# A change to a kernel

A Trainium2 kernel in raw Bass. Each change is traced through the code before it is run; then its result is given, and at the end why.

## The inputs

The reference program's inputs, by name, type and shape:

~~~text
x: float32 [4, 1024, 256]
ctx_768: float32 [4, 64, 192]
L0_xattn_Wq1: float32 [256, 1024]
L0_xattn_Wk1: float32 [256, 1024]
L0_xattn_Wv1: float32 [256, 1024]
L0_xattn_Wo1: float32 [1024, 256]
L0_xattn_bo1: float32 [256]
L0_xattn_Wq2: float32 [256, 1024]
L0_xattn_Wk2: float32 [192, 1024]
L0_xattn_Wv2: float32 [192, 1024]
L0_xattn_Wo2: float32 [1024, 256]
L0_xattn_bo2: float32 [256]
L0_xattn_Wp: float32 [256, 2048]
L0_xattn_bp: float32 [2048]
L0_xattn_W2: float32 [1024, 256]
L0_xattn_b2: float32 [256]
L0_xattn_g1: float32 [256]
L0_xattn_be1: float32 [256]
L0_xattn_g2: float32 [256]
L0_xattn_be2: float32 [256]
L0_xattn_g3: float32 [256]
L0_xattn_be3: float32 [256]
~~~

## The kernel

This version passes the check below. Parts that the changes do not touch are left out, as marked.

~~~python
from collections import namedtuple
from contextlib import ExitStack
import concourse.bass as bass
from concourse import mybir
from concourse.alu_op_type import AluOpType as ALU
F32 = mybir.dt.float32
F32R = mybir.dt.float32r
ACT = mybir.ActivationFunctionType
AX = mybir.AxisListType
PART = 128
BANK = 512
EPS = 1e-5
SEMAPHORES = """
    x_loaded0 x_loaded1 cols_loaded ctx_loaded wkv2_loaded0 wkv2_loaded1 wkv2_loaded2 wkv2_loaded3 wqk_loaded wv_loaded wq2_loaded wo2_loaded
    wo1_loaded rows_loaded bp_loaded keys2_stored values2_stored keys2_loaded values2_loaded wp_loaded w2_loaded
    xf_loaded0 xf_loaded1 xf_loaded2 xf_loaded3 x1_stored x2_stored y_stored
    const mask_made padded wqk_split wv_split ffn_split probs_added bias_added bias3_added scaled2 keys2_lo
# ... lines 18 to 24 stand in the diff
Semaphores = namedtuple("Semaphores", SEMAPHORES.split())
class Waits:
    def __init__(self, engine):
        self.engine, self.seen = engine, {}
    def wait_ge(self, semaphore, value):
        if self.seen.get(semaphore.name, 0) < value:
            self.engine.wait_ge(semaphore, value)
            self.seen[semaphore.name] = value
def numbered(keys):
    return {key: i + 1 for i, key in enumerate(keys)}
def block_kernel(nc, x, ctx, Wq1, Wk1, Wv1, Wo1, bo1, Wq2, Wk2, Wv2, Wo2, bo2, Wp, bp, W2, b2,
                 g1, be1, g2, be2, g3, be3, out):
    B, N, DIM = x.shape
# ... lines 38 to 45 left out
    KT = DIM // PART
    PAIRS = HEADS // 2
    TILES = N // PART
    CHUNKS = N // BANK
    TPC = BANK // PART
# ... lines 51 to 53 left out
    GROUPS_B = PAIRS // 4
    GROUPS = B * GROUPS_B
    BC = PAIRS * CHUNKS
    NC = B * BC
    PRING = PAIRS + 1
    ARING = 3
    NT = B * TILES
    ROUNDS = NC * TILES
    TERMS = ((0, 0), (0, 1), (1, 0))
    FIRST = ((0, 0),)
    stack = ExitStack()
    with stack:
# ... lines 66 to 69 left out
        def overlay(*specs):
            with ExitStack() as scope:
                return [scope.enter_context(nc.sbuf_tensor(n, [PART, *shape], dt)) for n, shape, dt in specs]
# ... lines 73 to 77 left out
        rows = sb("rows", [PART, 3, DIM])
        xres = sb("xres", [PART, 2, TILES, DIM])
        hT = sb("hT", [PART, 2, KT, N], F32R)
        xn = sb("xn", [PART, TPC, DIM])
# ... lines 82 to 94 left out
        (oT, pT, vT, acc, qk1, sums, qk0, shift, maxima, raw_qk, wqk, raw_v, wv, wo1) = overlay(
            ("oT", [PRING, N], F32),
            ("pT", [TILES, 2, BANK], F32),
            ("vT", [TILES, BANK], F32),
            ("acc", [ARING, 2, BANK], F32),
            ("qk1", [4, N], F32R),
            ("sums", [2, BANK], F32),
            ("qk0", [4, N], F32R),
            ("shift", [BANK], F32R),
            ("maxima", [PART], F32),
            ("raw_qk", [2, KT, PART], F32),
# ... lines 106 to 113 stand in the diff
            ("wq2T", [PAIRS, DIM], F32),
            ("oT_last", [N], F32),
            ("keys2", [B, KT, INNER], F32),
            ("kv2", [2, PAIRS, B * M], F32),
            ("wo2", [PAIRS, DIM], F32),
            ("ctx_sb", [2, CD], F32),
            ("ctxT", [2, B, M], F32))
        (values2,) = overlay(("values2", [B // 2, PAIRS, 2, DIM], F32))
        QF = 2 * FF // 4
        (wp0, wp1, wp2, wp3, _, crossB, valuesB_lo, turned_lo0, turned_lo1, w2, _, turned_lo2, _, valuesA, valuesA_lo, _,
         crossA, probs0, probs1, probs2, nmax2, lsum2, rsum2, _, turned0, turned1, turned2, valuesB) = overlay(
            *((f"wp{q}", [2, KT, 2, QF // 2], F32R) for q in range(4)),
            ("oT_rest", [N], F32),
            ("crossB", [2, KT, INNER], F32R),
            ("valuesB_lo", [PAIRS, DIM], F32R),
            *((f"turned_lo{n}", [PAIRS, PART], F32R) for n in range(2)),
            ("w2", [2, FT, DIM], F32R),
            ("acc_kept", [N], F32),
            ("turned_lo2", [PAIRS, PART], F32R),
            ("acc_rest", [N], F32),
            ("valuesA", [PAIRS, DIM], F32R),
            ("valuesA_lo", [PAIRS, DIM], F32R),
            ("sums_kept", [N], F32),
            ("crossA", [2, KT, INNER], F32R),
            *((f"probs{n}", [N], F32) for n in range(3)),
# ... lines 139 to 141 left out
            ("valuesB", [PAIRS, DIM], F32R))
        wp = (wp0, wp1, wp2, wp3)
        (wp0_in, wp1_in, wp2_in, wp3_in, _, w2_in) = overlay(
            *((f"wp{q}_in", [2, KT, 2, QF // 2], F32) for q in range(4)), ("before_w2", [9 * N], F32),
            ("w2_in", [2, FT, DIM], F32))
# ... lines 147 to 150 left out
        (_, uT0, _, uT1, _, gate, _, u_full) = overlay(
            ("wp_kept", [9 * N], F32),
            ("uT0", [2, FT, BANK], F32R),
            ("w2_kept", [7 * N], F32),
            ("uT1", [2, FT, BANK], F32R),
            ("crossA_kept", [N], F32),
            ("gate", [4, BANK], F32),
            ("probs_kept", [N + PART], F32),
            ("u_full", [3, BANK], F32))
        uT = (uT0, uT1)
        xf = xres[:, :, :, :].rearrange("p a (c t) n -> p (a c) t n", t=TPC)
        SC = [ps(f"score{i}", [PART, 2 * BANK]) for i in range(2)]
        FS = ps("first_score", [PART, 2 * BANK])
# ... lines 164 to 169 stand in the diff
        x2_dram = nc.dram_tensor("x_middle2", (NCH // 2, PART, TPC, DIM), F32, kind="Internal").ap()
        s = Semaphores(*(stack.enter_context(nc.semaphore(name)) for name in Semaphores._fields))
# ... lines 172 to 179 left out
        turn_of = {key: i for i, key in enumerate(TURNS)}
# ... lines 181 to 206 left out
        def weights_of(P):
            c = (P % PAIRS) * PART
            return slice(c, c + PART)
        CTX_BANKS = ("S0a", "S0b", "S1a", "S1b", "PV", "PJ")
        WQ2_BANKS = ("PV", "PJ", "S0a", "S0b")
        def fold_banks(n):
            return CTX_BANKS[2 * n % 6], CTX_BANKS[2 * n % 6 + 1]
        PASS_BANKS = (("T0", "T1"), ("PV", "PJ"))
# ... lines 215 to 220 left out
        def slot(C):
            P, c = divmod(C, CHUNKS)
            (b, n), D = divmod(C, BC), C // (4 * CHUNKS)
            jobs = [("max", C + 1, "T1")] if C + 1 < NC else []
# ... lines 225 to 232 stand in the diff
            jobs += [(*job, through[i % len(through)]) for i, job in enumerate(between)]
# ... lines 234 to 240 stand in the diff
            return jt
        @block.tensor
        def _(e):
            need = Waits(e)
            free = dict.fromkeys(banks, ((s.const, 0),))
            def bank_free(*names):
                for name in names:
                    for semaphore, value in free[name]:
                        need.wait_ge(semaphore, value)
            def turn_half(key, k, bank):
                need.wait_ge(*rows_there(key))
                need.wait_ge(s.const, 2)
                bank_free(bank)
# ... lines 254 to 257 left out
                free[bank] = ((s.hT_lo, turned_by(key, k)),)
            def turn_norm(key, through=("T0", "T1")):
                for k, bank in enumerate(through):
# ... lines 261 to 264 left out
            def context_turn():
                for a in range(2):
                    for k, rows_k in ((0, PART), (1, CREST)):
# ... lines 268 to 270 left out
                        bank_free(bank)
                        e.transpose(banks[bank][0:rows_k, 0:PART], ctx_sb[:, a, k * PART:k * PART + rows_k],
                                    ident[:, :]).then_inc(s.ctx_turned, 1)
                        free[bank] = ((s.ctx_copied, 2 * a + k + 1),)
# ... lines 275 to 298 left out
            def fold_keys(p):
# ... lines 300 to 309 left out
                for semaphore, bank in zip((s.keys2_v, s.keys2_a), fold_banks(p)):
                    free[bank] = ((semaphore, p + 1),)
# ... lines 312 to 325 left out
            def project_qk(P, u, bank="PJ"):
                kind, c = (1 if u < 2 else 0), u % 2
# ... lines 328 to 337 left out
            def project_v(D, jt, bank="PJ"):
                need.wait_ge(s.wv_split, 2 * (D + 1))
# ... lines 340 to 345 left out
                last.then_inc(s.v_projected, 1)
# ... lines 347 to 366 left out
            def score(R, part, head):
                C, jt = R // TILES, R % TILES
# ... lines 369 to 379 left out
                else:
# ... lines 381 to 383 left out
                    free[f"S{R % 2}" + "ab"[head]] = ((s.exponential, R + 1),)
            def attend(R):
                C, jt = R // TILES, R % TILES
                D, p = C // (4 * CHUNKS), C // CHUNKS % 4
                need.wait_ge(s.v_copied, TILES * D + jt + 1)
                need.wait_ge(s.exponential, R + 1)
                bank = "S0a" if C + 1 < NC else "PV"
                if jt == 0:
                    bank_free(bank)
                for head in range(2):
                    c0 = p * PART + head * DH
                    last = e.matmul(banks[bank][head * DH:(head + 1) * DH, :], vT[:, v_slot(D, jt), c0:c0 + DH],
                                    pT[:, jt, head, :], start=(jt == 0), stop=(jt == TILES - 1))
                last.then_inc(s.attended, 1)
                if jt == TILES - 1:
                    free[bank] = ((s.oT_written, C + 1),)
            def sum_keys(C, bank="PJ"):
                need.wait_ge(s.probs_added, (TILES - 1) * (C + 1))
                need.wait_ge(s.const, 5)
                bank_free(bank)
                for head in range(2):
                    last = e.matmul(banks[bank][head * DH:(head + 1) * DH, :], ones[:, :], acc[:, C % ARING, head, :],
                                    start=True, stop=True)
                last.then_inc(s.summed, 1)
                free[bank] = ((s.sum_copied, C + 1),)
            def sum_two(C, bank):
                need.wait_ge(s.probs_added, (TILES - 1) * (C + 2))
                need.wait_ge(s.const, 5)
                bank_free(bank)
                for o in range(2):
                    for head in range(2):
                        g = 2 * o + head
                        last = e.matmul(banks[bank][g * DH // 2:(g + 1) * DH // 2, :], ones[:, 0:DH // 2],
# ... lines 417 to 429 stand in the diff
                for job in jobs:
                    if job[0] == "qk":
# ... lines 432 to 436 left out
                    elif job[0] == "out1":
                        out1(*job[1:])
                    else:
                        turn_half(*job[1:])
            def score2(i):
                j, half_n = i // TILES, i // TPC % 2
                for half in range(2):
# ... lines 444 to 450 left out
                    bank_free(bank)
                    for n, (h, w) in enumerate(TERMS):
                        for k in range(KT):
                            last = e.matmul(banks[bank], hT[:, h, k, i % TILES * PART:(i % TILES + 1) * PART],
                                            keys_hl[j % 2][:, w, k, half * BANK:(half + 1) * BANK],
                                            start=(n == k == 0), stop=(n == 2 and k == KT - 1))
                    last.then_inc(s.scored2, 1)
                free[f"S{i % 2}a"] = ((s.exp2_first, i + 1),)
                free[f"S{i % 2}b"] = ((s.soft_sub, i + 1),)
            def turn2(i):
                for half in range(2):
                    bank = f"T{half}"
                    need.wait_ge(s.scaled2, i + 1)
                    bank_free(bank)
# ... lines 465 to 470 left out
            def out2(i):
# ... lines 472 to 475 left out
                for n, (w, v) in enumerate(TERMS):
                    if w:
                        need.wait_ge(s.p2T_v, 2 * i + 2)
# ... lines 479 to 499 left out
            def ffn_down(c, j):
                bank = ("PV", "PJ")[j % 2]
                need.wait_ge(s.u_hi, FT * (c + 1))
                need.wait_ge(s.u_lo, FT * (c + 1))
# ... lines 504 to 530 left out
            for C in range(NC):
                for jt in range(TILES):
                    for part in range(len(TERMS) + 1):
                        for head in range(2):
                            score(TILES * C + jt, part, head)
                    if C + 1 < NC:
                        for head in range(2):
                            first_score(*next_part(C + 1, jt), head)
# ... lines 539 to 542 left out
                for jt in range(TILES):
                    attend(TILES * C + jt)
                whole_array(slot(C))
            for i in range(NT + 3):
# ... lines 547 to 551 left out
                    score2(i)
                if i % TPC in (2, 3) and i // TPC + 1 < NCH:
                    turn_half((2, i // TPC + 1), i % TPC - 2, ("PJ", "PV")[i % 2])
# ... lines 555 to 561 stand in the diff
                    turn_norm((3, 0), ("S0a", "S0b"))
            for c in range(NCH + 1):
                for f in range(FT):
# ... lines 565 to 571 left out
        def _(e):
# ... lines 573 to 588 left out
            def ln_rows(key, root, src, mv, rs, slots=range(TPC)):
                need.wait_ge(s.ln_rstd, root)
                need.wait_ge(s.ln_turned, KT * turn_of[key])
                for j in slots:
                    e.tensor_scalar(xn[:, j, :], src(j), mv[:, j, 0:1], rs[:, j:j + 1],
                                    ALU.subtract, ALU.mult).then_inc(s.ln_rows, 1)
# ... lines 595 to 606 left out
            def turn_half(key, k, bank):
                hi, lo = (hT[:, w, k, key[1] % 2 * BANK:(key[1] % 2 + 1) * BANK] for w in range(2))
# ... lines 609 to 617 left out
                e.tensor_tensor(lo, banks[bank], hi.bitcast(F32), ALU.subtract).then_inc(s.hT_lo, 1)
# ... lines 619 to 640 left out
            def split_qk(P, u, bank="PJ"):
                kind, c = (1 if u < 2 else 0), u % 2
                span = slice(c * BANK, (c + 1) * BANK)
                need.wait_ge(s.split_hi, qk_of[P, u])
                hi, lo = (qk[P % 2][:, 2 * kind + w, span] for w in range(2))
                e.scalar_tensor_tensor(lo, banks[bank], SCALE if kind == 0 else 1.0, hi.bitcast(F32),
                                       ALU.mult, ALU.subtract).then_inc(s.split_lo, 1)
# ... lines 648 to 663 left out
                                banks[bank][:, 0:PART].unsqueeze(1).to_broadcast([PART, TPC, PART]),
                                mask[:, :].unsqueeze(2).to_broadcast([PART, TPC, PART]), ALU.mult).then_inc(s.shift_in, 1)
            def invert_sums(C, halves=(0, 1)):
# ... lines 667 to 672 stand in the diff
                e.tensor_tensor(xres[:, b % 2, t, :], banks[bank][:, 0:DIM], xres[:, b % 2, t, :], ALU.add
                                ).then_inc(s.x1_added, 1)
                need.wait_ge(s.x1_added, TILES * b + t + 1)
                ln_stats(xres[:, b % 2, t, :], mv2[:, TILES * b + t, :], (2, TILES * b + t))
            def whole_array(jobs):
                for job in jobs:
                    if job[0] == "qk":
                        split_qk(*job[1:])
                    elif job[0] == "out1":
                        out1(*job[1:])
# ... lines 683 to 686 left out
            def split_keys(k, half):
                hi, lo = (keys_hl[0][:, w, k, half * BANK:(half + 1) * BANK] for w in range(2))
                need.wait_ge(s.keys2_hi, k + 1)
                last = e.tensor_tensor(lo, lo.bitcast(F32), hi.bitcast(F32), ALU.subtract)
                if half:
                    last.then_inc(s.keys2_lo_v, 1)
            def soften2(i):
                P3 = probs[i % 3][:, :].rearrange("p (h m) -> p h m", h=HEADS)
                need.wait_ge(s.exp2, i + 1)
                e.tensor_reduce(lsum2[:, i % 2, HA:], P3[:, HA:], AX.X, ALU.add).then_inc(s.soft_sum, 1)
                need.wait_ge(s.soft_sum, i + 1)
                need.wait_ge(s.scaled2, max(i - 1, 0))
                e.reciprocal(rsum2[:, i % 2, :], lsum2[:, i % 2, :]).then_inc(s.soft_inverse, 1)
            def exponential2(i):
# ... lines 701 to 704 left out
                if i >= 2:
                    need.wait_ge(s.exp2, i - 1)
                    need.wait_ge(s.soft_sub, i - 1)
                e.tensor_reduce(nm, s3, AX.X, ALU.max, negate=True).then_inc(s.soft_max, 1)
                if i % TPC in (2, 3) and i // TPC + 1 < NCH:
                    turn_half((2, i // TPC + 1), i % TPC - 2, ("PJ", "PV")[i % 2])
                need.wait_ge(s.soft_max, i + 1)
                need.wait_ge(s.turned2, 2 * (i - 2) if i >= 3 else 0)
                need.wait_ge(s.max_turned, NC)
                e.tensor_tensor(P3[:, HB:], s3[:, HB:], nm[:, HB:].unsqueeze(2).to_broadcast([PART, HB, M]), ALU.add
                                ).then_inc(s.soft_sub, 1)
            def turn2(i):
                need.wait_ge(s.attended, ROUNDS)
                need.wait_ge(s.summed, summed_by(NC - 1))
                need.wait_ge(s.out2_product, max(i - 2, 0))
                for half in range(2):
                    hi, lo = (part[:, 4 * half:4 * half + 4, :].rearrange("p j n -> p (j n)") for part in turned[i % 3])
                    need.wait_ge(s.p2T_a, 2 * i + half + 1)
                    e.tensor_tensor(lo, banks[f"T{half}"], hi.bitcast(F32), ALU.subtract).then_inc(s.p2T_v, 1)
            def out2(i):
# ... lines 725 to 727 left out
                e.tensor_tensor(rows_of, banks[("PJ", "PV")[i % 2]][:, 0:DIM], rows_of, ALU.add
                                ).then_inc(s.x2_added, 1)
                need.wait_ge(s.x2_added, i + 1)
                ln_stats(rows_of, mv3[:, i, :], (3, i))
            def ffn_up(c, f):
# ... lines 733 to 736 left out
                need.wait_ge(s.u_lo, i - 2 if i >= 3 else 0)
                e.scalar_tensor_tensor(u_full[:, i % 3, :], banks[("S0b", "S1b")[f % 2]], bp_col[:, f:f + 1],
                                       gate[:, i % 4, :], ALU.add, ALU.mult).then_inc(s.gated, 1)
                need.wait_ge(s.u_hi, i + 1)
                need.wait_ge(s.gated, i + 1)
                need.wait_ge(s.down_product, TPC * (c - 1) if c >= 2 else 0)
                e.tensor_tensor(uT[c % 2][:, 1, f, :], u_full[:, i % 3, :], uT[c % 2][:, 0, f, :].bitcast(F32),
                                ALU.subtract).then_inc(s.u_lo, 1)
            def ffn_down(c, j):
                need.wait_ge(s.down_product, TPC * c + j + 1)
                need.wait_ge(s.bias3_added, c + 1)
                e.tensor_tensor(xf[:, c % 4, j, :], banks[("PV", "PJ")[j % 2]][:, 0:DIM], xf[:, c % 4, j, :],
                                ALU.add).then_inc(s.y_added, 1)
# ... lines 750 to 772 left out
            for C in range(NC):
                b, n = divmod(C, BC)
# ... lines 775 to 777 left out
                            row_max(*next_part(C + 1, i), head)
                    gather_max(C + 1)
                if C == NC - 1:
# ... lines 781 to 786 stand in the diff
                    stats1(b + 1, 2 * (n - 5))
                    stats1(b + 1, 2 * (n - 5) + 1)
                if n == BC - 6:
# ... lines 790 to 799 left out
            for i in range(NT + 3):
# ... lines 801 to 810 left out
                if i < TILES:
                    out1(B - 1, i, last_out1(i))
# ... lines 813 to 838 left out
        def _(e):
# ... lines 840 to 864 left out
            def hT_free(key):
                norm, i = key
                if norm == 1 and i >= CHUNKS:
                    b = i // CHUNKS
                    need.wait_ge(s.qk_projected, qk_of[PAIRS * b - 1, 2 + i % CHUNKS])
                    need.wait_ge(s.v_projected, GROUPS_B * TILES * b)
                elif norm == 2 and i < CHUNKS:
                    need.wait_ge(s.qk_projected, qk_of[PAIRS * B - 1, 2 + i])
                    need.wait_ge(s.v_projected, GROUPS * TILES)
# ... lines 874 to 893 left out
            def context_product(n):
                need.wait_ge(s.ctx_product, n + 1)
                e.copy(kv2[:, n // PAIRS, n % PAIRS, :], banks[CTX_BANKS[n % 6]][:, 0:B * M]).then_inc(s.kv2_a, 1)
# ... lines 897 to 907 left out
            def fold_values(n):
                half, b2 = divmod(n, B // 2)
                need.wait_ge(s.values2_product, n + 1)
                need.wait_ge(s.keys2_product, PAIRS)
                for head, bank in enumerate(fold_banks(n % 2)):
                    e.copy(values2[:, b2, 2 * half:2 * half + 2, head, :],
                           banks[bank].rearrange("p (o n) -> p o n", o=2)).then_inc(s.values2_a, 1)
            def split_qk(P, u, bank="PJ"):
                kind, c = (1 if u < 2 else 0), u % 2
# ... lines 917 to 919 left out
                e.activation(qk[P % 2][:, 2 * kind, c * BANK:(c + 1) * BANK], banks[bank], ACT.Copy,
                             scale=SCALE if kind == 0 else 1.0).then_inc(s.split_hi, 1)
            def copy_v(D, jt, bank="PJ"):
                n = TILES * D + jt
                need.wait_ge(s.v_projected, n + 1)
                need.wait_ge(s.values2_product, PAIRS // 2 * (B // 2))
                if D:
                    need.wait_ge(s.attended, (4 * CHUNKS * D - 1) * TILES + jt + 1)
                e.copy(vT[:, v_slot(D, jt), :], banks[bank]).then_inc(s.v_copied, 1)
            def exponential(R):
                jt = R % TILES
                need.wait_ge(s.scored, 2 * R + 2)
                need.wait_ge(s.keys2_stored, 16)
                if R >= TILES:
                    need.wait_ge(s.attended, R - TILES + 1)
                    need.wait_ge(s.probs_added, (TILES - 1) * (R // TILES - 1) + max(jt, 1))
                e.activation(pT[:, jt].rearrange("p h n -> p (h n)"), SC[R % 2][:, :], ACT.Exp
                             ).then_inc(s.exponential, 1)
            def write_oT(C):
                P, c = C // CHUNKS, C % CHUNKS
                need.wait_ge(s.attended, TILES * (C + 1))
                need.wait_ge(s.values2_stored, 16)
                if P >= PRING:
# ... lines 943 to 948 stand in the diff
                e.copy(sums[:, C % 2, :], banks[bank]).then_inc(s.sum_copied, 1)
            def copy_two(C, bank):
                need.wait_ge(s.summed, summed_by(C))
                for o in range(2):
                    need.wait_ge(s.oT_scaled, max(C + o - 1, 0))
                    for r in range(4):
                        g = 2 * o + r // 2
                        last = e.copy(sums[r * DH // 2:(r + 1) * DH // 2, o, :],
                                      banks[bank][g * DH // 2:(g + 1) * DH // 2, :])
                    last.then_inc(s.sum_copied, 1)
            def whole_array(jobs):
                for job in jobs:
# ... lines 961 to 966 left out
            def split_keys(j, k):
                hi, lo = (keys_hl[j % 2][:, w, k, :] for w in range(2))
                need.wait_ge(s.keys2_loaded, 16 * (j + 1))
                e.copy(hi, lo.bitcast(F32)).then_inc(s.keys2_hi, 1)
            def split_values(j, half):
                hi, lo = (part[:, 4 * half:4 * half + 4, :] for part in values[j % 2])
                need.wait_ge(s.values2_loaded, 32 * (j + 1))
                if j == 1:
                    need.wait_ge(s.out1_product, NT)
                e.copy(hi, lo.bitcast(F32)).then_inc(s.values2_hi, 1)
            def exponential2(i):
# ... lines 978 to 980 left out
                need.wait_ge(s.soft_max, i + 1)
# ... lines 982 to 984 left out
                need.wait_ge(s.soft_inverse, max(i - 1, 0))
# ... lines 986 to 989 left out
                need.wait_ge(s.soft_sub, i + 1)
                e.activation(probs[i % 3][:, BANK:], probs[i % 3][:, BANK:], ACT.Exp).then_inc(s.exp2, 1)
# ... lines 992 to 997 left out
            def ffn_up(c, f):
# ... lines 999 to 1002 left out
                need.wait_ge(s.gated, i - 3 if i >= 4 else 0)
                e.activation(gate[:, i % 4, :], banks[("S0a", "S1a")[f % 2]], ACT.Gelu,
                             bias=bp_col[:, FT + f:FT + f + 1]).then_inc(s.gelu, 1)
                need.wait_ge(s.gated, i + 1)
                need.wait_ge(s.down_product, TPC * (c - 1) if c >= 2 else 0)
                e.copy(uT[c % 2][:, 0, f, :], u_full[:, i % 3, :]).then_inc(s.u_hi, 1)
# ... lines 1009 to 1032 left out
            for C in range(NC):
                b, n = divmod(C, BC)
                norm_chunk = norm1 if b + 1 < B else norm2
                for jt in range(TILES):
                    exponential(TILES * C + jt)
                if n == BC - 7 and b + 1 < B:
                    ln_root(mv1[:, :, 1], (1, b + 1), (1, TILES * (b + 2) - 1))
                if n == BC - 7 and b + 1 == B:
                    ln_root(mv2[:, 0:NT - TILES, 1], (2, 0), (2, NT - TILES - 1))
                if n == BC - 7:
                    fetch_table(ACT.Exp, 2 + b)
                if n in (BC - 5, BC - 3):
                    norm_chunk(next_norm(b, int(n == BC - 3))[1])
                if C == NC - 2:
                    for k in range(KT):
                        split_keys(0, k)
                if C == NC - 1:
# ... lines 1050 to 1057 stand in the diff
                if i % TPC in (2, 3) and i // TPC + 1 < NCH:
                    turn_half((2, i // TPC + 1), i % TPC - 2, ("PJ", "PV")[i % 2])
                if i < NT:
# ... lines 1061 to 1082 left out
        def _(e):
            need = Waits(e)
            def split_weights(raw, hi, lo, semaphore, n):
                e.tensor_scalar(hi, raw, 1.0, 1.0, ALU.mult, ALU.mult).then_inc(semaphore, 1)
                need.wait_ge(semaphore, 2 * n + 1)
                e.tensor_tensor(lo, raw, hi.bitcast(F32), ALU.subtract).then_inc(semaphore, 1)
            def split_wqk(P):
                flat = "p i k n -> p (i k n)"
                need.wait_ge(s.wqk_loaded, 32 * (P + 1))
                need.wait_ge(s.qk_projected, 4 * (P - 1) if P >= 2 else 0)
                split_weights(raw_qk[:, :, :, :].rearrange(flat), wqk[:, P % 2, 0].rearrange(flat),
                              wqk[:, P % 2, 1].rearrange(flat), s.wqk_split, P)
            def split_wv(D):
# ... lines 1096 to 1101 stand in the diff
                b, t0 = i // CHUNKS, i % CHUNKS * TPC
                for t in range(t0, t0 + TPC):
                    need.wait_ge(*rows_there((1, i)))
# ... lines 1105 to 1112 left out
            def add_bias3(i):
                need.wait_ge(*rows_there((3, i)))
                need.wait_ge(s.rows_loaded, 48)
                e.tensor_tensor(xf[:, i % 4], xf[:, i % 4], rows[:, 2:3, :].to_broadcast([PART, TPC, DIM]), ALU.add
                                ).then_inc(s.bias3_added, 1)
            def add_probs(R):
                C, jt = R // TILES, R % TILES
                total = acc[:, C % ARING]
                need.wait_ge(s.exponential, R + 1)
                if jt == 1:
                    need.wait_ge(s.summed, summed_by(C - ARING) if C >= ARING else 0)
                    e.tensor_tensor(total, pT[:, jt - 1], pT[:, jt], ALU.add).then_inc(s.probs_added, 1)
                else:
                    need.wait_ge(s.probs_added, (TILES - 1) * C + jt - 1)
                    e.tensor_tensor(total, total, pT[:, jt], ALU.add).then_inc(s.probs_added, 1)
            def scale_oT(C):
                there = oT[:, C // CHUNKS % PRING, C % CHUNKS * BANK:(C % CHUNKS + 1) * BANK]
# ... lines 1130 to 1135 stand in the diff
                e.tensor_tensor(P3, P3, rsum2[:, i % 2, :].unsqueeze(2).to_broadcast([PART, HEADS, M]), ALU.mult
                                ).then_inc(s.scaled2, 1)
            def split_keys(j, k, half):
                hi, lo = (keys_hl[j % 2][:, w, k, half * BANK:(half + 1) * BANK] for w in range(2))
                need.wait_ge(s.keys2_hi, KT * j + k + 1)
                last = e.tensor_tensor(lo, lo.bitcast(F32), hi.bitcast(F32), ALU.subtract)
                if half:
                    last.then_inc(s.keys2_lo, 1)
            def split_values(j, half):
                hi, lo = (part[:, 4 * half:4 * half + 4, :] for part in values[j % 2])
                need.wait_ge(s.values2_hi, 2 * j + half + 1)
                e.tensor_tensor(lo, lo.bitcast(F32), hi.bitcast(F32), ALU.subtract).then_inc(s.values2_lo, 1)
            def split_ffn(n):
# ... lines 1149 to 1151 left out
                if n % 2:
                    part = slice(q * f4, (q + 1) * f4)
# ... lines 1154 to 1178 left out
            for C in range(NC):
                (P, c), (b, n) = divmod(C, CHUNKS), divmod(C, BC)
# ... lines 1181 to 1184 left out
                if C % (4 * CHUNKS) == 3 and C // (4 * CHUNKS) + 1 < GROUPS:
                    split_wv(C // (4 * CHUNKS) + 1)
                if b + 1 < B and n in (BC - 4, BC - 2):
# ... lines 1188 to 1193 stand in the diff
                if i == 3:
                    scale_oT(NC - 1)
                if 0 <= i - 1 < NT:
# ... lines 1197 to 1211 left out
        def _(e):
# ... lines 1213 to 1215 left out
            def load_wqk(P):
                need.wait_ge(s.wqk_split, 2 * P)
                for i, w in enumerate((Wq1, Wk1)):
                    e.dma_start(raw_qk[:, i], w.rearrange("(k p) n -> p k n", p=PART)[:, :, weights_of(P)]
                                ).then_inc(s.wqk_loaded, 16)
            def load_wv(D):
                c = D % GROUPS_B * BANK
                need.wait_ge(s.wv_split, 2 * D)
                e.dma_start(raw_v[:, :, :], Wv1.rearrange("(k p) n -> p k n", p=PART)[:, :, c:c + BANK]
# ... lines 1225 to 1229 left out
            def load_values2(j):
                b2, half = divmod(ORDER[j], 2)
                need.wait_ge(s.values2_stored, 16)
# ... lines 1233 to 1243 left out
            for i, w in enumerate((Wk2, Wv2)):
                for half in range(2):
                    part = slice(half * INNER // 2, (half + 1) * INNER // 2)
                    there = wkv2_loaded[2 * i + half]
                    e.dma_start(wkv2[:, i, 0, part], w[0:PART, part]).then_inc(there, 16)
                    e.dma_start(wkv2[0:CREST, i, 1, part], w[PART:CD, part]).then_inc(there, 16)
# ... lines 1250 to 1253 left out
            for i, v in enumerate((g1, be1, g2, be2, g3, be3)):
# ... lines 1255 to 1257 left out
            load_wv(0)
            for i, v in enumerate((bo1, bo2, b2)):
# ... lines 1260 to 1266 stand in the diff
            need.wait_ge(s.keys2_v, PAIRS)
            e.dma_start(keys2_dram, keys2[:, :, :, :].rearrange("p b k n -> p b (k n)")).then_inc(s.keys2_stored, 16)
            need.wait_ge(s.values2_a, PAIRS * (B // 2))
            e.dma_start(values2_dram, values2[:, :, :, :, :]).then_inc(s.values2_stored, 16)
            load_x(1)
            for P in range(B * PAIRS):
                if P % 4 == 0 and P // 4 + 1 < GROUPS:
                    load_wv(P // 4 + 1)
# ... lines 1275 to 1280 stand in the diff
                    need.wait_ge(s.x1_stored, 16 * b)
                    need.wait_ge(s.ln_agg, stat_of[2, TILES * b - 1])
                    if b + 1 < B:
                        load_x(b + 1)
# ... lines 1285 to 1290 stand in the diff
            need.wait_ge(s.max_turned, NC)
            load_values2(0)
            need.wait_ge(s.attended, ROUNDS)
            need.wait_ge(s.probs_added, (TILES - 1) * NC)
            load_keys2(1)
            load_values2(1)
            need.wait_ge(s.out1_product, NT)
# ... lines 1298 to 1303 left out
            for i in range(NCH // 2):
                need.wait_ge(s.x2_added, TPC * (i + 1))
# ... lines 1306 to 1315 left out
            for i in range(NCH):
                b, t0 = ORDER[FORDER[i] // CHUNKS], FORDER[i] % CHUNKS * TPC
                pieces = [slice(0, TPC)] if i + 1 < NCH else [slice(j, j + 1) for j in range(TPC)]
                for part in pieces:
                    need.wait_ge(s.y_added, TPC * i + part.stop)
                    e.dma_start(out[b, (t0 + part.start) * PART:(t0 + part.stop) * PART, :].rearrange(
                        "(t p) d -> p t d", p=PART), xf[:, i % 4, part]).then_inc(s.y_stored, 16)
                if i + 4 < NCH:
                    need.wait_ge(s.y_stored, 16 * (i + 1))
                    e.dma_start(xf[:, i % 4], x2_dram[FORDER[i + 4]]).then_inc(xf_loaded[i % 4], 16)
            need.wait_ge(s.keys2_stored, 16)
            need.wait_ge(s.values2_stored, 16)
            need.wait_ge(s.x1_stored, 16 * (B - 1))
            need.wait_ge(s.x2_stored, 16 * NCH // 2)
            need.wait_ge(s.y_stored, 16 * (NCH + TPC - 1))
_NAMES = ["x", "ctx_768"] + ["L0_xattn_" + n for n in (
    "Wq1 Wk1 Wv1 Wo1 bo1 Wq2 Wk2 Wv2 Wo2 bo2 Wp bp W2 b2 g1 be1 g2 be2 g3 be3").split()]
def kernel(**inputs):
# ... lines 1334 to 1339 left out
    for name in _NAMES:
        a = np.ascontiguousarray(inputs[name])
        arrays[f"in_{name}"] = a
        args.append(nc.dram_tensor(f"in_{name}", a.shape, mb.dt.from_np(a.dtype), kind="ExternalInput").ap())
    shape = inputs["x"].shape
    args.append(nc.dram_tensor("out_x", shape, mb.dt.float32, kind="ExternalOutput").ap())
# ... lines 1346 to 1348 left out
~~~

## The check

Each version is built for the chip and then run in the instruction-level simulator with its race detector on. The run must end, and the outputs must be finite and agree with the reference within bounds. A version can fail by a data race, a semaphore race, a deadlock, NaN or inf, wrong values, a read of memory that it has not written, or a refusal by the build. The simulator fills memory that was never written with NaN and refuses most reads of bytes that still belong to an earlier tile.

## Change 1, to the kernel above

~~~diff
--- before.py
+++ after.py
@@ -18,7 +18,7 @@
     ctx_turned ctx_product wq2_turned keys2_product values2_product ln_turned qk_projected v_projected first_scored0 first_scored1
     max_turned scored attended summed out1_product scored2 turned2 out2_product up_product down_product
     ctx_copied wq2T_in_v keys2_v ln_stats ln_agg ln_rstd ln_rows ln_negated hT_full_v hT_lo split_lo row_max max_in
-    sum_inverse oT_scaled x1_added x2_added soft_max soft_sub soft_sum soft_inverse p2T_v gated u_lo y_added
+    sum_inverse oT_scaled oT_hi oT_lo wo1_made_a wo1_lo wo1_stored wo1_hi wo1_again x1_added x2_added soft_max soft_sub soft_sum soft_inverse p2T_v gated u_lo y_added
     ln_root ln_centred ln_rows_a hT_hi hT_full kv2_a wq2T_in keys2_a values2_a split_hi v_copied shift_in exponential oT_written sum_copied
     keys2_hi keys2_lo_v exp2_first exp2 p2T_a gelu u_hi values2_hi values2_lo
 """
@@ -106,8 +106,16 @@
             ("wqk", [2, 2, 2, KT, PART], F32R),
             ("raw_v", [KT, BANK], F32),
             ("wv", [2, KT, BANK], F32R),
-            ("wo1", [PAIRS, DIM], F32))
+            ("wo1", [PAIRS, DIM], F32R))
         qk = (qk0, qk1)
+        _, *places = overlay(("oT_kept", [PRING, N], F32),
+                             *((f"oT_part{n}", [PAIRS, PART], F32R) for n in range(6)))
+        oT_parts = (places[0:2], places[2:4], places[4:6], places[0:2])
+        wo1_hi = wv[:, :, :, :].rearrange("p w k n -> p (w k n)")
+        _, wo1_in = overlay(
+            ("kept_all", [(PRING + TILES) * N + TILES * BANK + (2 * ARING + 3) * BANK + 8 * N + PART
+                          + 10 * KT * PART + 3 * KT * BANK], F32), ("wo1_in", [PAIRS, DIM], F32))
+        _, wo1_made = overlay(("oT_first", [PRING - 2, N], F32), ("wo1_made", [PAIRS, DIM], F32R))
         (wkv2, wq2, wq2T, _, keys2, kv2, wo2, ctx_sb, ctxT) = overlay(
             ("wkv2", [2, 2, INNER], F32),
             ("wq2", [KT, INNER], F32),
@@ -164,6 +172,7 @@
         PX = ps("attn_project", [PART, 2 * BANK])
         banks = {"S0a": SC[0][:, 0:BANK], "S0b": SC[0][:, BANK:], "S1a": SC[1][:, 0:BANK],
                  "S1b": SC[1][:, BANK:], "T0": FS[:, 0:BANK], "T1": FS[:, BANK:], "PV": PX[:, 0:BANK], "PJ": PX[:, BANK:]}
+        wo1_dram = nc.dram_tensor("wo1_leading", (PART, PAIRS * DIM), F32, kind="Internal").ap()
         keys2_dram = nc.dram_tensor("keys2_all", (PART, B, KT * INNER), F32, kind="Internal").ap()
         values2_dram = nc.dram_tensor("values2_all", (PART, B // 2, PAIRS, 2, DIM), F32, kind="Internal").ap()
         x1_dram = nc.dram_tensor("x_middle1", (B - 1, PART, TILES, DIM), F32, kind="Internal").ap()
@@ -225,8 +234,6 @@
             between = []
             if n - BC + 4 in range(CHUNKS if b + 1 < B else 1):
                 between += [("ln", next_norm(b, n - BC + 4), k) for k in range(KT)]
-            if b and n in (1, 2):
-                between += [("out1", b - 1, TPC * (n - 1) + t) for t in range(TPC)]
             if C % (4 * CHUNKS) == 4 * CHUNKS - 1 and D + 1 < GROUPS:
                 between += [("v", D + 1, jt) for jt in range(TILES)]
             through = ("PV", "T0") if between and between[0][0] == "ln" else ("PV", "S0b", "S1a")
@@ -234,7 +241,14 @@
             after = P + 1 + c
             if after < B * PAIRS:
                 jobs += [("qk", after, 1 - c, "S1b"), ("qk", after, 3 - c, "PJ")]
-            return jobs
+            return jobs + [("out1", *tile, through[i % len(through)]) for i, tile in enumerate(out1_tiles(C))]
+        def out1_tiles(C):
+            b, n = divmod(C, BC)
+            return [(b - 1, TPC * (n - 1) + t) for t in range(TPC)] if b and n in (1, 2) else []
+        def ring_pieces(b):
+            first = PAIRS * b % PRING
+            m = min(PAIRS, PRING - first)
+            return [(slice(first, first + m), slice(0, m))] + [(slice(0, PAIRS - m), slice(m, PAIRS))] * (m < PAIRS)
         def last_out1(i):
             return ("PJ", "PV")[(i + (i == 2)) % 2]
         def v_slot(D, jt):
@@ -417,13 +431,27 @@
                                         acc[:, (C + o) % ARING, head, :], start=True, stop=True)
                 last.then_inc(s.summed, 1)
                 free[bank] = ((s.sum_copied, C + 2),)
-            def out1(b, t, bank="PJ"):
+            def out1_whole(b, t, bank):
                 need.wait_ge(s.oT_scaled, BC * (b + 1) - (1 if t < TPC else 0))
-                need.wait_ge(s.wo1_loaded, 16)
+                need.wait_ge(s.wo1_again, 16)
                 bank_free(bank)
                 for p in range(PAIRS):
                     last = e.matmul(banks[bank][:, 0:DIM], oT[:, (PAIRS * b + p) % PRING, t * PART:(t + 1) * PART],
-                                    wo1[:, p, :], start=(p == 0), stop=(p == PAIRS - 1))
+                                    wo1_in[:, p, :], start=(p == 0), stop=(p == PAIRS - 1))
+                last.then_inc(s.out1_product, 1)
+                free[bank] = ((s.x1_added, TILES * b + t + 1),)
+            def out1(b, t, bank):
+                weights = (wo1_hi, wo1[:, :, :].rearrange("p q n -> p (q n)"))
+                need.wait_ge(s.wo1_hi, 16 * (b + 1))
+                need.wait_ge(s.wo1_lo, 4)
+                need.wait_ge(s.oT_hi, TILES * b + t + 1)
+                need.wait_ge(s.oT_lo, TILES * b + t + 1)
+                bank_free(bank)
+                for i, (o, w) in enumerate(TERMS):
+                    for p in range(PAIRS):
+                        last = e.matmul(banks[bank][:, 0:DIM], oT_parts[t % TPC][o][:, p, :],
+                                        weights[w][:, p * DIM:(p + 1) * DIM],
+                                        start=(i == p == 0), stop=(i == 2 and p == PAIRS - 1))
                 last.then_inc(s.out1_product, 1)
                 free[bank] = ((s.x1_added, TILES * b + t + 1),)
             def whole_array(jobs):
@@ -555,7 +583,7 @@
                 if 3 <= i < NT:
                     out2(i - 3)
                 if i < TILES:
-                    out1(B - 1, i, last_out1(i))
+                    out1_whole(B - 1, i, last_out1(i))
                 if i == 1:
                     sum_keys(NC - 1, "T0")
                 if i == NT:
@@ -667,6 +695,10 @@
                 part = slice(halves[0] * BANK // 2, (halves[-1] + 1) * BANK // 2)
                 need.wait_ge(s.sum_copied, C + 1)
                 e.reciprocal(sums[:, C % 2, part], sums[:, C % 2, part]).then_inc(s.sum_inverse, len(halves))
+            def split_wo1(q):
+                hi, lo = (w[:, 2 * q:2 * q + 2, :] for w in (wo1_made, wo1))
+                need.wait_ge(s.wo1_made_a, q + 1)
+                e.tensor_tensor(lo, wo1_in[:, 2 * q:2 * q + 2, :], hi.bitcast(F32), ALU.subtract).then_inc(s.wo1_lo, 1)
             def out1(b, t, bank="PJ"):
                 need.wait_ge(s.out1_product, TILES * b + t + 1)
                 need.wait_ge(s.bias_added, bias_of[1, TILES * b + t])
@@ -781,6 +813,8 @@
                     split_keys(0, 0)
                     split_keys(0, 1)
                     split_keys(1, 0)
+                if 1 <= C <= 4:
+                    split_wo1(C - 1)
                 if C >= 2:
                     invert_sums(C - 2)
                 if b + 1 < B and 5 <= n < 5 + TILES // 2:
@@ -943,6 +977,20 @@
                     b = (P - PRING) // PAIRS
                     need.wait_ge(s.out1_product, TILES * b + TPC * (c + 1))
                 e.copy(oT[:, P % PRING, c * BANK:(c + 1) * BANK], banks["S0a" if C + 1 < NC else "PV"]).then_inc(s.oT_written, 1)
+            def split_wo1(q):
+                need.wait_ge(s.wo1_loaded, 16)
+                need.wait_ge(s.values2_stored, 16)
+                e.copy(wo1_made[:, 2 * q:2 * q + 2, :], wo1_in[:, 2 * q:2 * q + 2, :]).then_inc(s.wo1_made_a, 1)
+            def split_oT(C, b, t):
+                j = t % TPC
+                need.wait_ge(s.oT_scaled, BC * (b + 1) - (1 if t < TPC else 0))
+                need.wait_ge(s.attended, TILES * C + 2 * j + 1)
+                need.wait_ge(s.probs_added, (TILES - 1) * C + max(2 * j, 1))
+                if j == 3:
+                    need.wait_ge(s.out1_product, TILES * b + t - j + 1)
+                for there, pairs in ring_pieces(b):
+                    last = e.copy(oT_parts[j][0][:, pairs, :], oT[:, there, t * PART:(t + 1) * PART])
+                last.then_inc(s.oT_hi, 1)
             def copy_sums(C, bank="PJ"):
                 need.wait_ge(s.summed, summed_by(C))
                 need.wait_ge(s.oT_scaled, C - 1)
@@ -1050,8 +1098,14 @@
                     copy_sums(C - 1, "T0")
                 elif C and C % 2 == 0:
                     copy_two(C - 2, "T0")
+                if C < 4:
+                    split_wo1(C)
+                for tile in out1_tiles(C)[0:3]:
+                    split_oT(C, *tile)
                 write_oT(C)
                 whole_array(slot(C))
+                for tile in out1_tiles(C)[3:]:
+                    split_oT(C, *tile)
             for i in range(NT + 3):
                 if 0 <= i - 2 < NT:
                     turn2(i - 2)
@@ -1096,6 +1150,7 @@
                 flat = "p k n -> p (k n)"
                 need.wait_ge(s.wv_loaded, 16 * (D + 1))
                 need.wait_ge(s.v_projected, TILES * D)
+                need.wait_ge(s.out1_product, D // 2 * TILES if D % 2 else 0)
                 split_weights(raw_v[:, :, :].rearrange(flat), wv[:, 0].rearrange(flat), wv[:, 1].rearrange(flat),
                               s.wv_split, D)
             def add_bias1(i):
@@ -1130,6 +1185,16 @@
                 need.wait_ge(s.sum_inverse, 2 * (C + 1))
                 need.wait_ge(s.oT_written, C + 1)
                 e.tensor_tensor(there, there, sums[:, C % 2, :], ALU.mult).then_inc(s.oT_scaled, 1)
+            def split_oT(C, b, t):
+                j = t % TPC
+                hi, lo = oT_parts[j]
+                need.wait_ge(s.oT_hi, TILES * b + t + 1)
+                need.wait_ge(s.attended, TILES * C + 2 * j + 2)
+                need.wait_ge(s.probs_added, (TILES - 1) * C + 2 * j + 1 if j < 3 else 0)
+                for there, pairs in ring_pieces(b):
+                    last = e.tensor_tensor(lo[:, pairs, :], oT[:, there, t * PART:(t + 1) * PART],
+                                           hi[:, pairs, :].bitcast(F32), ALU.subtract)
+                last.then_inc(s.oT_lo, 1)
             def scale2(i):
                 P3 = probs[i % 3][:, :].rearrange("p (h m) -> p h m", h=HEADS)
                 need.wait_ge(s.soft_inverse, i + 1)
@@ -1188,6 +1253,8 @@
                     add_bias1(CHUNKS * (b + 1) + (n == BC - 2))
                 for jt in range(1, TILES):
                     add_probs(TILES * C + jt)
+                    for tile in out1_tiles(C)[{4: slice(0, 2), 5: slice(2, 3), 6: slice(3, 4)}.get(jt, slice(0, 0))]:
+                        split_oT(C, *tile)
                     if C == NC - 1 and jt in (2, 4):
                         scale_oT(C - 3 + jt // 2)
             for i in range(NT + 3):
@@ -1260,7 +1327,7 @@
                 e.dma_start(rows[:, i, :], v.rearrange("(a n) -> a n", a=1).to_broadcast([PART, DIM])
                             ).then_inc(s.rows_loaded, 16)
             load_wqk(1)
-            e.dma_start(wo1[:, :, :], Wo1.rearrange("(q p) n -> p q n", p=PART)).then_inc(s.wo1_loaded, 16)
+            e.dma_start(wo1_in[:, :, :], Wo1.rearrange("(q p) n -> p q n", p=PART)).then_inc(s.wo1_loaded, 16)
             e.dma_start(bp_col[:, :], bp.rearrange("(f p) -> p f", p=PART),
                         allow_slow_non_contiguous=True).then_inc(s.bp_loaded, 16)
             need.wait_ge(s.keys2_a, PAIRS)
@@ -1275,6 +1342,14 @@
                 if P + 2 < B * PAIRS:
                     load_wqk(P + 2)
                 b = P // PAIRS
+                if P == 2:
+                    need.wait_ge(s.wo1_made_a, 4)
+                    e.dma_start(wo1_dram, wo1_made[:, :, :].bitcast(F32).rearrange("p q n -> p (q n)")
+                                ).then_inc(s.wo1_stored, 16)
+                if P % PAIRS == 0 and b:
+                    need.wait_ge(s.wo1_stored, 16)
+                    need.wait_ge(s.v_projected, TILES * (GROUPS_B * b + 1))
+                    e.dma_start(wo1_hi.bitcast(F32), wo1_dram).then_inc(s.wo1_hi, 16)
                 if P % PAIRS == 1 and b:
                     need.wait_ge(s.x1_added, TILES * b)
                     e.dma_start(x1_dram[b - 1], xres[:, (b - 1) % 2]).then_inc(s.x1_stored, 16)
@@ -1285,6 +1360,8 @@
                     else:
                         load_x1(0)
                         load_x1(1)
+            need.wait_ge(s.out1_product, TILES * (B - 1))
+            e.dma_start(wo1_in[:, :, :], Wo1.rearrange("(q p) n -> p q n", p=PART)).then_inc(s.wo1_again, 16)
             need.wait_ge(s.scored, 2 * ROUNDS - 4 * TILES)
             load_keys2(0)
             need.wait_ge(s.scored, 2 * ROUNDS)
~~~

### Trace

1. Hunks in diff order.
- Semaphores: adds oT_hi, oT_lo, wo1_made_a, wo1_lo, wo1_stored, wo1_hi, wo1_again.
- Overlays: wo1 becomes F32R. oT_part0..5 lie past oT, wo1_hi is a view of wv, wo1_in lies after "kept_all", and wo1_made lies after [PRING-2, N].
- DRAM: adds wo1_dram.
- slot: the out1 jobs move to the end. Adds out1_tiles and ring_pieces.
- PE: out1_whole (F32, waits wo1_again) and a three-term out1. The tail calls out1_whole.
- Vector: split_wo1(C-1) for C=1..4.
- Scalar: split_wo1(C) for C<4, and split_oT around write_oT and whole_array.
- GpSimd: an extra wait in split_wv, and split_oT after add_probs at jt=4,5,6.
- Sync: Wo1 goes to wo1_in, a store at P==2, a wo1_hi load at P=8,16,24, and a reload of wo1_in.

2. Sizes. The printed shapes fit N=1024, TILES=8, CHUNKS=2, TPC=4, PAIRS=8, KT=2, DIM=256, B=4, so BC=16 and PRING=9. In elements: oT 9216, pT 8192, vT 4096, acc 3072, qk1 4096, sums 1024, qk0 4096, shift 512, maxima 128, raw_qk 512, wqk 2048, raw_v 1024, wv 2048. wo1 therefore starts at 40064. "kept_all" is 17408+4096+4608+8192+128+2560+3072 = 40064, so wo1_in has exactly wo1's bytes. wv holds 2048 elements, as PAIRS*DIM needs. The total footprint does not grow.

3. Is the in-place split of wo1 sound? Scalar writes wo1_made from wo1_in. Vector waits `s.wo1_made_a, q + 1`, then writes lo over the same elements it reads. Scalar's read of those bytes precedes its increment. PE waits `s.wo1_lo, 4`. This closes.

4. oT_parts begin at 9216, which is pT. Place n is pT[n] (1024 elements). Tile j writes hi to pT[2j] and lo to pT[2j+1]. At C=17, j=0, hi waits attended 137 and probs_added 120, which is add jt=1, the one reading pT[0] and pT[1]. At j=2, hi waits attended 141 and probs_added 123. The lo for j=2 waits probs_added 124. All readers are covered.

5. Tile j=3 reuses places 0,1. Hi waits `out1_product, TILES*b + t - j + 1`, which is 1 for the first group: tile 0's matmuls have finished. Lo waits oT_hi, which comes after that. The next exponential, R=144, overwrites pT[0]. It waits `s.scored, 2*R + 2`, whose matmuls follow out1 in PE order, and matmuls complete in order. PE had itself waited for oT_hi and oT_lo. Closed.

6. Can these waits form a cycle? At C=17 scalar finishes all exponentials, then writes hi for tiles 0..2. Tile 2 needs add jt=4, which GpSimd does before its first split_oT. PE's attends need only exponentials and banks. Tile 3's hi comes after scalar's whole_array, whose qk jobs PE issues before out1. Tile 3 needs out1 of tile 0, whose operands are ready. write_oT(18) waits out1_product 4, supplied by slot 17. No cycle appears.

7. Ring. b=0 gives slots 0..7; b=1 gives slot 8, then 0..6; b=2 gives 7,8, then 0..5. ring_pieces yields these. write_oT(18) fills oT[0], chunk 0, while tiles 4..6 read chunk 1; write_oT(19) waits out1_product 8. The tile reads are protected.

8. wv as wo1_hi. At P=8 the load waits v_projected 24, meaning D=2 is projected (slot 15). GpSimd's next rewrite, D=3 at C=19, waits `s.out1_product, D // 2 * TILES` = 8. PE waits wo1_hi 16, 32, 48 for its three batches. Both directions are ordered. The wait at D=3 is fed by slots 17 and 18, both earlier, so it does not block.

9. Tail reload. Sync waits out1_product 24 before overwriting lo in wo1_in. out1_whole waits wo1_again 16. That wait replaces wo1_loaded and names the right DMA. The operands there are both F32.

10. wo1_made starts at 7168 and covers oT[7] and oT[8]. Before it, values2 (elements 0..8191) used part of those bytes. Scalar's split_wo1 waits `s.values2_stored, 16`, so the front side closes. wq2T lies under values2, so its readers are already behind.

11. The back side of wo1_made. Its readers are Vector's split_wo1, finished at C=4, and the Sync store `e.dma_start(wo1_dram, wo1_made...)`, issued at P==2 after wo1_made_a 4, with completion on wo1_stored. The next writer is write_oT(14): P=7, so `oT[:, P % PRING, 0:512]` is oT[7], bytes of wo1_made. write_oT(15) and write_oT(16), write_oT(17) cover the rest. Does anything make scalar wait for the store?

12. write_oT waits attended 8*(C+1) and values2_stored 16. The out1_product branch needs P >= 9, so it does not apply at P=7 or 8. Scalar's printed loop has no wait on wo1_stored. The only printed wait on wo1_stored is Sync's, at P=8. After it Sync waits v_projected 24, which slot 15 produces after attend(15), so that Sync wait gates nothing scalar needs at C=14. wo1_made_a orders only the store's start.

13. Could a later DMA on Sync carry the order, since load_wqk(5) and others are awaited by GpSimd and lead on to PE and scalar? The Trainium skill's DMA page says completion is not FIFO per issuing engine and that the completion semaphore is the ordering a kernel author has. A later load's count does not show that the store's other engines finished reading. The code follows this elsewhere: it waits x1_stored before load_x, and y_stored before reloading xf, on this very queue. The store's read and scalar's write of oT[7] are thus unordered, though far apart in time.

14. Some scalar helper bodies, such as norm_chunk, are left out. `wo1_stored` is new, and no added line there waits for it.

15. Remaining places. out1 banks rotate over PV, S0b, S1a, and free[] is set to x1_added as before. Reading wo1_hi as F32R after a DMA written through a F32 bitcast carries values already rounded by scalar's copy; whether the build objects cannot be seen here.

16. Weighing. Values, ring arithmetic, pT reuse and waits hold. One fault stands: the store of wo1_made is read by DMA while nothing orders write_oT(14) behind it. It exists on every run for a happens-before detector, and would be missed only if the detector treats one queue's DMAs as completing in order. The forecast is a data race on wo1_made / oT[7].

Verdict before the run: it fails with a data race (chance of passing: 27 in 100).

### Result

The version passed the check.

## Why change 1 passed

A near version read memory that it had not written, or went out of bounds:

~~~text
RuntimeError: Attempt to read data for sbuf tensor wv (id: 40) accessed memory that's potentially conflicting with
  - wo1_hi_in (line 72, 
~~~

From that version to this one (the hunks that bear on the fault; 6 others are left out):

~~~diff
--- before.py
+++ after.py
@@ -112,8 +112,8 @@
                              *((f"oT_part{n}", [PAIRS, PART], F32R) for n in range(6)))
         oT_parts = (places[0:2], places[2:4], places[4:6], places[0:2])
-        _, wo1_hi_in, wo1_in = overlay(
+        wo1_hi = wv[:, :, :, :].rearrange("p w k n -> p (w k n)")
+        _, wo1_in = overlay(
             ("kept_all", [(PRING + TILES) * N + TILES * BANK + (2 * ARING + 3) * BANK + 8 * N + PART
-                          + 10 * KT * PART + KT * BANK], F32),
-            ("wo1_hi_in", [PAIRS, DIM], F32), ("wo1_in", [PAIRS, DIM], F32))
+                          + 10 * KT * PART + 3 * KT * BANK], F32), ("wo1_in", [PAIRS, DIM], F32))
         _, wo1_made = overlay(("oT_first", [PRING - 2, N], F32), ("wo1_made", [PAIRS, DIM], F32R))
         (wkv2, wq2, wq2T, _, keys2, kv2, wo2, ctx_sb, ctxT) = overlay(
@@ -442,7 +442,6 @@
                 free[bank] = ((s.x1_added, TILES * b + t + 1),)
             def out1(b, t, bank):
-                flat = "p w k n -> p (w k n)"
-                weights = (wv[:, :, :, :].rearrange(flat), wo1[:, :, :].rearrange("p q n -> p (q n)"))
-                need.wait_ge(s.wo1_hi_loaded, 16 * (b + 1))
+                weights = (wo1_hi, wo1[:, :, :].rearrange("p q n -> p (q n)"))
+                need.wait_ge(s.wo1_hi, 16 * (b + 1))
                 need.wait_ge(s.wo1_lo, 4)
                 need.wait_ge(s.oT_hi, TILES * b + t + 1)
@@ -1352,6 +1350,5 @@
                     need.wait_ge(s.wo1_stored, 16)
                     need.wait_ge(s.v_projected, TILES * (GROUPS_B * b + 1))
-                    e.dma_start(wo1_hi_in[:, :, :].rearrange("p q n -> p (q n)"), wo1_dram
-                                ).then_inc(s.wo1_hi_loaded, 16)
+                    e.dma_start(wo1_hi.bitcast(F32), wo1_dram).then_inc(s.wo1_hi, 16)
                 if P % PAIRS == 1 and b:
                     need.wait_ge(s.x1_added, TILES * b)
~~~

The easiest place to break was the reuse of `wv` for the leading half of Wo1. The rule comes from the message and the check: most reads under one tensor's name are refused when their bytes still belong to another.

The near version loaded `wo1_hi_in[:, :, :]` by DMA, while `out1` built its weights from `wv[:, :, :, :].rearrange(flat)`. The bytes coincided: `kept_all` with `+ KT * BANK` ends at element 38016, where `wv` starts. The reader was likely PE's `out1`. Here `wo1_hi = wv[:, :, :, :].rearrange("p w k n -> p (w k n)")` is a view, so `e.dma_start(wo1_hi.bitcast(F32), wo1_dram)` writes and `out1` reads under one name.

Order holds too. The load waits `v_projected` 24, 40 and 56, `out1` waits `wo1_hi` 16, 32 and 48, and `split_wv` waits `out1_product` before rewriting.

The store of `wo1_made` against `write_oT(14)` is a write after a read. The Trainium skill's page on DMA says that when a later descriptor completes on the same engine queue, the earlier one has finished reading. `load_wqk(7)` follows the store, spans 128 partitions as it does, and feeds pair 7's scores.

On a chip. No chip run of this version is shown, and a pass in the simulator leaves that open.

The trace in hindsight. Step 13 went wrong: "A later load's count does not show that the store's other engines finished reading." The cited warning concerns a later DMA on one engine and writes not yet landed. It was assumed to cover reads on 16 engines. Both the store and the `raw_qk` loads have 128 partitions outermost, so each uses the same 16 engines, and `need.wait_ge(s.wqk_loaded, 32 * (P + 1))` takes full counts. Each `load_wqk` waits for the previous split, so the counts do not mix.

From there, `wqk_split`, the projections, the scores and `attended` lead to `write_oT(14)`; the projection's own wait is not printed. Step 16 falls with it. Step 12 is true as far as it goes, but the absence of a scalar wait on `wo1_stored` leaves no race. Which rule the detector itself uses is not shown.

Step 8 checked the order on `wv` correctly but never asked under which name its bytes were written, the risk the near version shows.

To carry over. When a buffer is lent to other data, check that the write and the read use the same tensor, not just the same bytes. When compute overwrites a DMA's source, check whether a later full-count DMA on the same queue and the same engines already proves the read finished.
